# A change to a kernel

A Trainium2 kernel in Tile for eight cores. Each change is traced through the code before it is run; then its result is given, and at the end why.

## The inputs

From the reference program:

~~~python
kernel_name = 'mk_perceiver_d1_seqx_r2_71a59c'
~~~

The reference program's inputs, by name, type and shape, before any split over the cores:

~~~text
x: bfloat16 [16, 64, 1024]
ctx_2048: bfloat16 [16, 1601, 1024]
L0_xattn_conv_w: bfloat16 [64, 64]
L0_xattn_conv_b: bfloat16 [64]
L0_xattn_bn_gamma: bfloat16 [64]
L0_xattn_bn_beta: bfloat16 [64]
L0_attn_Wq: bfloat16 [1024, 1024]
L0_attn_Wk: bfloat16 [1024, 1024]
L0_attn_Wv: bfloat16 [1024, 1024]
L0_attn_Wo: bfloat16 [1024, 1024]
L0_attn_lambda_q1: bfloat16 [64]
L0_attn_lambda_k1: bfloat16 [64]
L0_attn_lambda_q2: bfloat16 [64]
L0_attn_lambda_k2: bfloat16 [64]
L0_attn_g: bfloat16 [128]
L0_ffn_W1: bfloat16 [4096, 1024]
L0_ffn_b1: bfloat16 [4096]
L0_ffn_W2: bfloat16 [1024, 4096]
L0_ffn_b2: bfloat16 [1024]
~~~

## The kernel

This version passes the check below. Lines that stand in the diff are not repeated here, as marked.

~~~python
import math
from concourse import mybir
from concourse.bass import MemoryType
from concourse.masks import make_identity
BF = mybir.dt.bfloat16
F32 = mybir.dt.float32
I16 = mybir.dt.int16
ALU = mybir.AluOpType
AF = mybir.ActivationFunctionType
AX = mybir.AxisListType
ALL = ("core_a", "core_b", "hbm")
# ... lines 12 to 18 stand in the diff
        "x": (ALL, None, None),
        "ctx_2048": (ALL, None, None),
        "L0_ffn_W1": (ALL, None),
        "L0_ffn_b1": (ALL,),
        "L0_ffn_W2": (None, ALL),
    }
def kernel(tc, ins, outs):
    nc = tc.nc
    x = ins["x"].rearrange("b c n -> (b c) n")
# ... lines 28 to 33 stand in the diff
    psum = tc.alloc_tile_pool(name="psum", bufs=1, space=MemoryType.PSUM)
    def mm(name):
        return psum.tile([128, 512], F32, name=name, tag="mm", bufs=5)
    def tp(name):
        return psum.tile([128, 8, 128], BF, name=name, tag="tp", bufs=3)
    def P(shape, dt, name):
        return pers.tile(shape, dt, name=name)
    x_bf = P([128, 1024], BF, "x_bf")
    x1 = P([128, 1024], F32, "x1")
    x1b = P([128, 1024], BF, "x1b")
    x1T = P([128, 8, 128], BF, "x1T")
    xx1 = P([128, 1024], F32, "xx1")
    x1c = x1
    tt = x1
    x2 = P([128, 1024], F32, "x2")
    xnb = x1b
    wq = P([128, 8, 1024], BF, "wq")
    wk = P([128, 8, 1024], BF, "wk")
    wv = P([128, 8, 1024], BF, "wv")
    w1T = P([128, 8, 512], BF, "w1T")
    w2T = P([128, 4, 1024], BF, "w2T")
    idn = P([128, 128], BF, "idn")
# ... lines 56 to 69 stand in the diff
    b2 = P([128, 1024], BF, "b2")
    abd = P([128, 8, 128], BF, "abd")
    s_i = [0]
    def sc(n=1):
        a = s_i[0]
        s_i[0] += 1
        return P([128, n], F32, f"sc{a}")
    wpool = tc.alloc_tile_pool(name="wpool", bufs=1)
    ctxp = tc.alloc_tile_pool(name="ctxp", bufs=1)
    nc.sync.dma_start(out=x_bf[:], in_=x)
    cx = [ctxp.tile([128, 13, 1024], BF, name=f"cx{b}") for b in range(2)]
    wn = [wpool.tile([128, 4096], BF, name=f"wn{j}") for j in range(2)]
    def load_ctx(b, t0, t1):
        nc.sync.dma_start(out=cx[b][:, t0:t1, :], in_=ctx[b, t0 * 128:t1 * 128, :].rearrange("(t p) n -> p t n", p=128))
    for t0 in range(0, 12, 2):
        for b in range(2):
            load_ctx(b, t0, t0 + 2)
    for b in range(2):
        nc.sync.dma_start(out=cx[b][0:65, 12, :], in_=ctx[b, 1536:1601, :])
    for h in range(2):
        nc.sync.dma_start(out=wn[0][:, h * 2048:(h + 1) * 2048].rearrange("p (t n) -> p t n", t=2), in_=ins["L0_ffn_W1"][h * 256:(h + 1) * 256, :].rearrange("(t p) n -> p t n", p=128))
    for h in range(2):
        nc.sync.dma_start(out=wn[1][:, h * 2048:(h + 1) * 2048].rearrange("p (t n) -> p t n", t=4), in_=ins["L0_ffn_W2"][h * 512:(h + 1) * 512, :].rearrange("(t p) n -> p t n", p=128))
    def load_w(t, name):
# ... lines 94 to 108 stand in the diff
        for h in range(2):
# ... lines 110 to 195 stand in the diff
    ft = sc(4)
    V.tensor_tensor(out=ft[:], in0=f[:], in1=rsum[:], op=ALU.mult)
    V.tensor_reduce(out=tot[:], in_=ft[:], axis=AX.X, op=ALU.add)
    V.reciprocal(out=rt[:], in_=tot[:])
    wcs = P([128, 4, 130], BF, "wcs")
# ... lines 201 to 277 stand in the diff
        A.activation(out=tt[:, hs], in_=tt[:, hs], func=AF.Relu, bias=bbi[:], scale=bsc[:])
        V.tensor_tensor(out=x2[:, hs], in0=tt[:, hs], in1=xx1[:, hs], op=ALU.add)
# ... lines 280 to 422 stand in the diff
                    ph[ht] = mm("ph")
                for k in range(4):
# ... lines 425 to 459 stand in the diff
    V.reciprocal(out=inv[:], in_=scl[:])
    ob = late.tile([128, 1024], BF, name="ob", tag="onb")
    oall = [wv[:, 2 * q:2 * q + 2, :].rearrange("p a (c f) -> p (a c) f", f=256) for q in range(4)]
    ov = out.rearrange("(r p) n -> p r n", p=128)
    with tc.collective(replica_groups=GROUPS, shared_outs=oall, sems=4) as cc:
        for q in range(4):
            qs = slice(q * 256, q * 256 + 256)
            A.activation(out=yf[:, qs], in_=yf[:, qs], func=AF.Relu, scale=inv[:], bias=seven[:])
            V.tensor_scalar(out=yf[:, qs], in0=yf[:, qs], scalar1=14.0, scalar2=MAGIC - 7.0, op0=ALU.min, op1=ALU.add)
            V.tensor_scalar(out=yf[:, qs], in0=yf[:, qs], scalar1=MAGIC, scalar2=scl[:], op0=ALU.subtract, op1=ALU.mult)
            V.tensor_tensor(out=ob[:, qs], in0=yf[:, qs], in1=x3[:, qs], op=ALU.add)
            cc.remote_dma_broadcast_einops(oall[q], ob[:, qs], remote_sem=cc.sems[q], repeat="R p f -> S p R f")
        for q in range(4):
# ... lines 473 to 478 stand in the diff
    pers.release()
~~~

## The check

Each version is built for the chip and then run in the instruction-level simulator with its race detector on. The run must end, and the outputs must be finite and agree with the reference within bounds. A version can fail by a data race, a semaphore race, a deadlock, NaN or inf, wrong values, a read of memory that it has not written, or a refusal by the build. The simulator fills memory that was never written with NaN and refuses most reads of bytes that still belong to an earlier tile. Tile gives a tile its slot at its first write; tiles of one tag take their slots in the order in which the code first writes them, while other ready work may be reordered; a deadlock over slots is found when the kernel is built. The race detector takes semaphore waits and drains, with what follows from them, as order. Queue order serves between TensorE's matmuls and transposes, except in the row-tile case below; on another engine it does not order a compute instruction's write after an earlier compute instruction's read, whatever the distance. It also counts as data races, when nothing orders them, two engines on one PSUM bank and 32-partition quadrant, reads included; two matmuls from different row tiles of one tiling mode into one bank and quadrant; and two Pool instructions in which different Q7 cores both read or both write the same 16 partitions, the cores being counted from each operand's start partition. A wait on an engine's compute instruction covers its earlier compute instructions. Most reads of SBUF or PSUM bytes last written under another tensor's name are refused, padding included.

## Change 1, to the kernel above

~~~diff
--- before.py
+++ after.py
@@ -12,7 +12,7 @@
 GROUPS = [list(range(8))]
 LAMBDA_INIT = 0.8 - 0.6 * math.exp(-0.3 * 12)
 M = 1601
-CHUNKS = [(0, 512), (512, 512), (1024, 512), (1536, 65)]
+CHUNKS = [(0, 512), (512, 512), (1024, 384), (1408, 193)]
 MAGIC = 12582912.0
 def input_shard_spec():
     return {
@@ -28,6 +28,9 @@
     ctx = ins["ctx_2048"]
     out = outs[0].rearrange("b c n -> (b c) n")
     V, A, G, T = nc.vector, nc.scalar, nc.gpsimd, nc.tensor
+    EN = mybir.EngineType
+    order = tc.manual_schedule(engines={EN.PE, EN.DVE, EN.Activation, EN.SP})
+    order.__enter__()
     def ap3(t, k):
         return t[:].rearrange("p (a b) -> p a b", a=k)
     pers = tc.alloc_tile_pool(name="pers", bufs=1)
@@ -56,14 +59,13 @@
     idf = P([128, 128], F32, "idf")
     onesf = P([128, 128], F32, "onesf")
     comb = P([128, 128], F32, "comb")
-    mask = P([128, 64], F32, "mask")
-    mtmp = P([128, 64], F32, "mtmp")
+    maskb = P([128, 8, 64], BF, "maskb")
     nhalf = P([128, 8], F32, "nhalf")
     wc = P([128, 130], F32, "wc")
     wcn = P([128, 128], BF, "wcn")
-    cb = P([128, 1], F32, "cb")
-    gam = P([128, 1], F32, "gam")
-    bet = P([128, 1], F32, "bet")
+    smb = P([128, 4], BF, "smb")
+    smf = P([128, 4], F32, "smf")
+    cb, gam, bet = smf[:, 0:1], smf[:, 1:2], smf[:, 2:3]
     gat = P([128, 1], F32, "gat")
     lq = P([128, 4, 64], F32, "lq")
     b1 = P([128, 4], F32, "b1")
@@ -94,15 +96,20 @@
         for h in range(4):
             nc.sync.dma_start(out=t[:, 2 * h:2 * h + 2, :], in_=ins[name][h * 256:(h + 1) * 256, :].rearrange("(t p) n -> p t n", p=128))
     load_w(wq, "L0_attn_Wq")
-    load_w(wk, "L0_attn_Wk")
-    load_w(wv, "L0_attn_Wv")
+    nc.sync.dma_start(out=b2[:], in_=ins["L0_ffn_b2"][:].partition_broadcast(128))
+    bw = P([128, 4], F32, "bw")
     make_identity(nc, idn[:])
+    G.memset(nhalf[:], -0.5)
+    G.memset(bw[:], 0.0)
     G.memset(wcn[:], 0.0)
-    G.memset(nhalf[:], -0.5)
-    def rstd_of(var, eps):
-        ve, r = sc(), sc()
+    for h in range(2):
+        r = slice(64 * h, 64 * h + 64)
+        for i, n in enumerate(("L0_xattn_conv_b", "L0_xattn_bn_gamma", "L0_xattn_bn_beta")):
+            A.dma_start(out=smb[r, i:i + 1], in_=ins[n][:].unsqueeze(1))
+    def rstd_of(var, eps, n=1):
+        ve, r = sc(n), sc(n)
         V.tensor_scalar(out=ve[:], in0=var, scalar1=eps, scalar2=None, op0=ALU.add)
-        G.tensor_tensor(out=r[:], in0=ve[:], in1=nhalf[:, 0:1], op=ALU.pow)
+        G.tensor_tensor(out=r[:], in0=ve[:], in1=nhalf[:, 0:n], op=ALU.pow)
         return r
     def stats(src):
         st, mv = P([128, 12], F32, f"st{s_i[0]}"), sc(2)
@@ -110,86 +117,86 @@
             V.bn_stats(out=st[:, 6 * h:6 * h + 6], in_=src[:, 512 * h:512 * h + 512])
         V.bn_aggr(out=mv[:], in_=st[:])
         return mv
-    def transpose8(dst, src, scale=None):
-        pt = tp("ptx")
-        for k in range(8):
-            T.transpose(pt[:, k, :], src[:, k * 128:(k + 1) * 128], idn[:])
-        if scale is None:
-            V.tensor_copy(out=dst[:, 0:4, :], in_=pt[:, 0:4, :])
-            A.copy(out=dst[:, 4:8, :], in_=pt[:, 4:8, :])
-        else:
-            V.tensor_scalar(out=dst[:, 0:4, :], in0=pt[:, 0:4, :], scalar1=scale, scalar2=None, op0=ALU.mult)
-            A.mul(out=dst[:, 4:8, :], in_=pt[:, 4:8, :], mul=scale)
+    def norm_T(dst, nb, src, mv, rs):
+        nmr = sc()
+        V.scalar_tensor_tensor(out=nmr[:], in0=mv[:, 0:1], scalar=-1.0, in1=rs[:], op0=ALU.mult, op1=ALU.mult)
+        A.activation(out=nb[:, 512:1024], in_=src[:, 512:1024], func=AF.Identity, bias=nmr[:], scale=rs[:])
+        V.tensor_scalar(out=nb[:, 0:512], in0=src[:, 0:512], scalar1=mv[:, 0:1], scalar2=rs[:], op0=ALU.subtract, op1=ALU.mult)
+        for h in range(2):
+            pt = tp("ptx")
+            for k in range(4):
+                T.transpose(pt[:, k, :], nb[:, h * 512 + k * 128:h * 512 + (k + 1) * 128], idn[:])
+            (A.copy if h else V.tensor_copy)(out=dst[:, 4 * h:4 * h + 4, :], in_=pt[:, 0:4, :])
     mv = stats(x_bf)
     rs = rstd_of(mv[:, 1:2], 1e-5)
-    V.tensor_scalar(out=x1b[:], in0=x_bf[:], scalar1=mv[:, 0:1], scalar2=rs[:], op0=ALU.subtract, op1=ALU.mult)
-    transpose8(x1T, x1b)
-    V.tensor_scalar(out=x1[:], in0=x_bf[:], scalar1=mv[:, 0:1], scalar2=rs[:], op0=ALU.subtract, op1=ALU.mult)
+    norm_T(x1T, x1b, x_bf, mv, rs)
     for h in range(2):
         r = slice(64 * h, 64 * h + 64)
         G.dma_start(out=wcn[r, r], in_=ins["L0_xattn_conv_w"][:, :])
-    for t, n in ((cb, "L0_xattn_conv_b"), (gam, "L0_xattn_bn_gamma"), (bet, "L0_xattn_bn_beta")):
-        for h in range(2):
-            G.dma_start(out=t[64 * h:64 * h + 64, :], in_=ins[n][:].unsqueeze(1))
-    G.dma_start(out=gat[:], in_=ins["L0_attn_g"][:].unsqueeze(1))
     for i, n in enumerate(["q1", "k1", "q2", "k2"]):
         G.dma_start(out=lq[:, i, :], in_=ins["L0_attn_lambda_" + n][:].partition_broadcast(128))
     G.dma_start(out=b1[:], in_=ins["L0_ffn_b1"][:].rearrange("(t p) -> p t", p=128))
-    nc.sync.dma_start(out=b2[:], in_=ins["L0_ffn_b2"][:].partition_broadcast(128))
-    G.memset(onesf[:], 1.0)
-    G.memset(abd[:], 0.0)
-    V.tensor_copy(out=idf[:], in_=idn[:])
-    V.tensor_tensor(out=comb[:, 0:64], in0=idf[:, 0:64], in1=idf[:, 64:128], op=ALU.add)
-    V.tensor_scalar(out=comb[:, 64:128], in0=comb[:, 0:64], scalar1=1.0 / 16, scalar2=None, op0=ALU.mult)
-    V.tensor_copy(out=comb[:, 0:64], in_=comb[:, 64:128])
-    G.memset(mask[:], 0.0)
-    G.memset(mtmp[:], 0.0)
-    G.affine_select(out=mask[:], in_=mask[:], compare_op=ALU.is_ge, fill=-1e30, base=0, pattern=[[-1, 64]], channel_multiplier=1)
-    G.affine_select(out=mtmp[:], in_=mtmp[:], compare_op=ALU.is_ge, fill=-1e30, base=-64, pattern=[[-1, 64]], channel_multiplier=1)
-    V.tensor_copy(out=mask[64:128, :], in_=mtmp[64:128, :])
+    G.dma_start(out=gat[:], in_=ins["L0_attn_g"][:].unsqueeze(1))
     E = ctxp.tile([128, M], BF, name="E")
     nmx = P([128, 4], F32, "nmx")
     rsum = P([128, 4], F32, "rsum")
-    ev = 0
-    for ci, (m0, w) in enumerate(CHUNKS):
-        cT = [wpool.tile([128, 8, 512], BF, name=f"cT{b}", bufs=2) for b in range(2)]
-        nt = (w + 127) // 128
-        for i in range(nt):
-            mt = m0 // 128 + i
-            ms = min(128, M - mt * 128)
-            for b in range(2):
-                pt = tp("ptc")
-                for k in range(8):
-                    T.transpose(pt[:, k, 0:ms], cx[b][0:ms, mt, k * 128:(k + 1) * 128], idn[0:ms, 0:ms])
-                dst = cT[b][:, :, i * 128:i * 128 + ms]
-                if ev % 5 in (1, 3):
-                    A.copy(out=dst, in_=pt[:, :, 0:ms])
-                else:
-                    V.tensor_copy(out=dst, in_=pt[:, :, 0:ms])
-                ev += 1
+    CH = [0, 0, 0, 0, 1, 1, 1, 1, 2, 2, 2, 3, 3]
+    cT = {}
+    def energies(ci):
+        m0, w = CHUNKS[ci]
         en = mm("en")
         for k in range(8):
             for b in range(2):
-                T.matmul(en[b * 64:b * 64 + 64, 0:w], lhsT=x1T[:, k, b * 64:b * 64 + 64], rhs=cT[b][:, k, 0:w], start=k == 0, stop=k == 7)
+                T.matmul(en[b * 64:b * 64 + 64, 0:w], lhsT=x1T[:, k, b * 64:b * 64 + 64], rhs=cT[ci, b][:, k, 0:w], start=k == 0, stop=k == 7)
         V.tensor_reduce(out=nmx[:, ci:ci + 1], in_=en[:, 0:w], axis=AX.X, op=ALU.max, negate=True)
         A.activation(out=E[:, m0:m0 + w], in_=en[:, 0:w], func=AF.Exp, bias=nmx[:, ci:ci + 1], accum_out=rsum[:, ci:ci + 1])
-    pw = tp("pw")
-    T.transpose(pw[:, 0, :], wcn[:], idn[:])
-    V.tensor_copy(out=wc[:, 0:128], in_=pw[:, 0, :])
-    G.memset(wc[:, 128:130], 0.0)
-    G.memset(wc[0:64, 128:129], 1.0)
-    G.memset(wc[64:128, 129:130], 1.0)
-    G.tensor_tensor(out=xx1[:], in0=x_bf[:], in1=x1[:], op=ALU.add)
-    G.tensor_scalar(out=x1c[:], in0=x1[:], scalar1=cb[:], scalar2=None, op0=ALU.subtract)
-    lp = P([128, 2, 64], F32, "lp")
-    V.tensor_tensor(out=lp[:], in0=lq[:, 0:4:2, :], in1=lq[:, 1:4:2, :], op=ALU.mult)
-    ls, le, lam = sc(2), sc(2), sc()
-    V.tensor_reduce(out=ls[:], in_=lp[:], axis=AX.X, op=ALU.add)
-    A.activation(out=le[:], in_=ls[:], func=AF.Exp)
-    V.tensor_tensor(out=lam[:], in0=le[:, 0:1], in1=le[:, 1:2], op=ALU.subtract)
-    V.tensor_scalar(out=lam[:], in0=lam[:], scalar1=LAMBDA_INIT, scalar2=None, op0=ALU.add)
-    gsc = sc()
-    V.tensor_scalar(out=gsc[:], in0=gat[:], scalar1=1.0 - LAMBDA_INIT, scalar2=None, op0=ALU.mult)
+    def background(s):
+        if s == 2:
+            V.tensor_scalar(out=x1[:], in0=x_bf[:], scalar1=mv[:, 0:1], scalar2=rs[:], op0=ALU.subtract, op1=ALU.mult)
+            G.tensor_tensor(out=xx1[:], in0=x_bf[:], in1=x1[:], op=ALU.add)
+            G.memset(maskb[:], 0.0)
+            G.affine_select(out=maskb[0:64], in_=maskb[0:64], compare_op=ALU.is_ge, fill=-1e30, base=0, pattern=[[0, 8], [-1, 64]], channel_multiplier=1)
+            G.affine_select(out=maskb[64:128], in_=maskb[64:128], compare_op=ALU.is_ge, fill=-1e30, base=0, pattern=[[0, 8], [-1, 64]], channel_multiplier=1)
+            G.memset(onesf[:], 1.0)
+            G.memset(abd[:], 0.0)
+            G.memset(wc[:, 128:130], 0.0)
+            G.memset(wc[0:64, 128:129], 1.0)
+            G.memset(wc[64:128, 129:130], 1.0)
+        if s == 6:
+            V.tensor_copy(out=idf[:], in_=idn[:])
+            V.tensor_tensor(out=comb[:, 0:64], in0=idf[:, 0:64], in1=idf[:, 64:128], op=ALU.add)
+            V.tensor_scalar(out=comb[:, 64:128], in0=comb[:, 0:64], scalar1=1.0 / 16, scalar2=None, op0=ALU.mult)
+            V.tensor_copy(out=comb[:, 0:64], in_=comb[:, 64:128])
+        if s == 10:
+            V.tensor_copy(out=smf[:, 0:3], in_=smb[:, 0:3])
+            G.tensor_scalar(out=x1c[:], in0=x1[:], scalar1=cb, scalar2=None, op0=ALU.subtract)
+        if s == 14:
+            pw = tp("pw")
+            T.transpose(pw[:, 0, :], wcn[:], idn[:])
+            V.tensor_copy(out=wc[:, 0:128], in_=pw[:, 0, :])
+    steps = [(mt, b) for t0 in range(0, 13, 2) for b in range(2) for mt in range(t0, min(t0 + 2, 13))]
+    due = {}
+    for s, (mt, b) in enumerate(steps):
+        ci = CH[mt]
+        m0 = CHUNKS[ci][0]
+        if (ci, b) not in cT:
+            cT[ci, b] = wpool.tile([128, 8, 512], BF, name=f"cT{b}", bufs=2)
+        ms = min(128, M - mt * 128)
+        pt = tp("ptc")
+        for k in range(8):
+            T.transpose(pt[:, k, 0:ms], cx[b][0:ms, mt, k * 128:(k + 1) * 128], idn[0:ms, 0:ms])
+        dst = cT[ci, b][:, :, mt * 128 - m0:mt * 128 - m0 + ms]
+        if s % 5 in (1, 3):
+            A.copy(out=dst, in_=pt[:, :, 0:ms])
+        else:
+            V.tensor_copy(out=dst, in_=pt[:, :, 0:ms])
+        background(s)
+        if all(st in steps[:s + 1] for st in steps if CH[st[0]] == ci):
+            due[s + 2] = ci
+        if s in due:
+            energies(due.pop(s))
+    for ci in due.values():
+        energies(ci)
     nm, f, tot, rt = sc(), sc(4), sc(), sc()
     V.tensor_reduce(out=nm[:], in_=nmx[:], axis=AX.X, op=ALU.min)
     A.activation(out=f[:], in_=nmx[:], func=AF.Exp, bias=nm[:], scale=-1.0)
@@ -201,77 +208,96 @@
     for ci in range(4):
         V.tensor_scalar(out=wcs[:, ci, :], in0=wc[:], scalar1=f[:, ci:ci + 1], scalar2=rt[:], op0=ALU.mult, op1=ALU.mult)
     aT = ctxp.tile([128, 13, 2, 64], BF, name="aT")
-    for g0 in range(0, 13, 3):
+    def attnT(g0):
         n = min(3, 13 - g0)
         pa = mm("pa")
         ms = 128 if g0 < 12 else 65
         for i in range(n):
             mt = g0 + i
-            T.matmul(pa[0:ms, i * 130:i * 130 + 130], lhsT=E[:, mt * 128:mt * 128 + ms], rhs=wcs[:, mt // 4, :], start=True, stop=True)
+            T.matmul(pa[0:ms, i * 130:i * 130 + 130], lhsT=E[:, mt * 128:mt * 128 + ms], rhs=wcs[:, CH[mt], :], start=True, stop=True)
         pav = pa[0:ms, 0:n * 130].rearrange("p (i c) -> p i c", c=130)
         den = P([128, 3, 2], F32, f"den{g0}")
         V.tensor_scalar(out=den[0:ms, 0:n, :], in0=pav[:, :, 128:130], scalar1=1e-9, scalar2=None, op0=ALU.add)
         V.reciprocal(out=den[0:ms, 0:n, :], in_=den[0:ms, 0:n, :])
         V.tensor_tensor(out=aT[0:ms, g0:g0 + n, :, :], in0=pav[:, :, 0:128].rearrange("p i (b c) -> p i b c", b=2),
                         in1=den[0:ms, 0:n, :].unsqueeze(3).to_broadcast([ms, n, 2, 64]), op=ALU.mult)
+    def xr_mm(xr, c0, w, mts):
+        for mt in mts:
+            ms = 128 if mt < 12 else 65
+            for b in range(2):
+                T.matmul(xr[b * 64:b * 64 + 64, 0:w], lhsT=aT[0:ms, mt, b, :], rhs=cx[b][0:ms, mt, c0:c0 + w], start=mt == 0, stop=mt == 12)
+    bst = P([128, 18], F32, "bst")
+    def t_stats(i, xr, c0, w):
+        V.tensor_tensor(out=tt[:, c0:c0 + w], in0=x1c[:, c0:c0 + w], in1=xr[:, 0:w], op=ALU.subtract)
+        V.bn_stats(out=bst[:, 6 * i:6 * i + 6], in_=tt[:, c0:c0 + w])
+    xr0 = mm("xr")
+    for g0 in range(0, 13, 3):
+        attnT(g0)
+        if g0 >= 3:
+            xr_mm(xr0, 0, 512, range(g0 - 3, g0))
+    xr_mm(xr0, 0, 512, [12])
+    xr1, xr2 = mm("xr"), mm("xr")
+    xr_mm(xr1, 512, 256, range(13))
+    xr_mm(xr2, 768, 256, range(13))
+    a1 = wpool.tile([128, 4096], BF, name="a1", tag="cT0", bufs=2)
+    for q in range(2):
+        A.activation(out=a1[:, q * 2048:q * 2048 + 2048], in_=wn[0][:, q * 2048:q * 2048 + 2048], func=AF.Abs)
+    t_stats(0, xr0, 0, 512)
+    V.tensor_tensor(out=a1[:, 0:1024], in0=a1[:, 0:1024], in1=a1[:, 1024:2048], op=ALU.max)
+    V.tensor_tensor(out=a1[:, 2048:3072], in0=a1[:, 2048:3072], in1=a1[:, 3072:4096], op=ALU.max)
+    t_stats(1, xr1, 512, 256)
+    V.tensor_tensor(out=a1[:, 0:1024], in0=a1[:, 0:1024], in1=a1[:, 2048:3072], op=ALU.max)
+    V.tensor_tensor(out=a1[:, 0:512], in0=a1[:, 0:512], in1=a1[:, 512:1024], op=ALU.max)
+    V.tensor_tensor(out=a1[:, 0:256], in0=a1[:, 0:256], in1=a1[:, 256:512], op=ALU.max)
+    V.tensor_reduce(out=bw[:, 2:3], in_=a1[:, 0:256], axis=AX.X, op=ALU.max)
+    t_stats(2, xr2, 768, 256)
+    bsv = bst[:].rearrange("p (a b) -> p a b", b=3)
+    ctxp.release()
+    late = tc.alloc_tile_pool(name="late", bufs=1)
+    wo = late.tile([128, 8, 1024], BF, name="wo")
+    x3 = late.tile([128, 1024], F32, name="x3")
+    V.bn_aggr(out=bw[:, 0:2], in_=bst[:])
+    V.scalar_tensor_tensor(out=bw[:, 1:2], in0=bw[:, 0:1], scalar=bw[:, 0:1], in1=bw[:, 1:2], op0=ALU.mult, op1=ALU.add)
     def allgather(dst, src):
         with tc.collective(replica_groups=GROUPS, shared_outs=[dst], sems=1) as cc:
             (recv,) = cc.sems
             cc.remote_dma_broadcast_einops(dst, src, remote_sem=recv, repeat="R p f -> S p R f")
             cc.wait_inc(recv, 16, acquire=[dst])
-    wmx = sc(2)
-    for j in range(2):
-        a1 = wpool.tile([128, 4096], BF, name="a1", tag="cT0", bufs=2)
-        for q in range(2):
-            qs = slice(q * 2048, q * 2048 + 2048)
-            V.tensor_scalar(out=a1[:, qs].bitcast(I16), in0=wn[j][:, qs].bitcast(I16), scalar1=0x7FFF, scalar2=None, op0=ALU.bitwise_and)
-            V.tensor_tensor(out=a1[:, q * 2048:q * 2048 + 1024], in0=a1[:, q * 2048:q * 2048 + 1024], in1=a1[:, q * 2048 + 1024:q * 2048 + 2048], op=ALU.max)
-        V.tensor_tensor(out=a1[:, 0:1024], in0=a1[:, 0:1024], in1=a1[:, 2048:3072], op=ALU.max)
-        V.tensor_tensor(out=a1[:, 0:512], in0=a1[:, 0:512], in1=a1[:, 512:1024], op=ALU.max)
-        V.tensor_reduce(out=wmx[:, j:j + 1], in_=a1[:, 0:512], axis=AX.X, op=ALU.max)
-    wall = P([128, 8, 2], F32, "wall")
-    allgather(wall[:], wmx[:])
-    def allmax(src, name):
+    ball = P([128, 8, 4], F32, "ball")
+    allgather(ball[:], bw[:])
+    G.tensor_copy(out=wk[0:1, 0, 0:4], in_=ball[0:1, 0, 0:4])
+    load_w(wk, "L0_attn_Wk")
+    load_w(wv, "L0_attn_Wv")
+    load_w(wo, "L0_attn_Wo")
+    def allmax(src):
         pm = mm("pm")
         T.transpose(pm[:, 0:128], src.to_broadcast([128, 128]), idf[:])
         r = sc()
         V.tensor_reduce(out=r[:], in_=pm[:, 0:128], axis=AX.X, op=ALU.max)
         return r
+    def warm(n):
+        pd = mm("warm")
+        for i in range(n):
+            T.matmul(pd[:], lhsT=idn[:], rhs=wq[:, 0, 0:512], start=True, stop=True)
+    warm(8)
+    pb = mm("pb")
+    T.matmul(pb[:, 0:32], lhsT=comb[:], rhs=ball[:].rearrange("p r f -> p (r f)"), start=True, stop=True)
     wgm = sc(2)
-    V.tensor_reduce(out=wgm[:], in_=wall[:].rearrange("p r f -> p f r"), axis=AX.X, op=ALU.max)
-    dl, ndl = sc(2), sc(2)
-    for j in range(2):
-        r = allmax(wgm[:, j:j + 1], f"wm{j}")
-        V.tensor_scalar(out=dl[:, j:j + 1], in0=r[:], scalar1=0.05, scalar2=None, op0=ALU.mult)
-    V.tensor_scalar(out=ndl[:], in0=dl[:], scalar1=-1.0, scalar2=None, op0=ALU.mult)
-    bst = P([128, 12], F32, "bst")
-    for h in range(2):
-        xr = mm("xr")
-        for mt in range(13):
-            ms = 128 if mt < 12 else 65
-            for b in range(2):
-                T.matmul(xr[b * 64:b * 64 + 64, :], lhsT=aT[0:ms, mt, b, :], rhs=cx[b][0:ms, mt, h * 512:h * 512 + 512], start=mt == 0, stop=mt == 12)
-        V.tensor_tensor(out=tt[:, h * 512:h * 512 + 512], in0=x1c[:, h * 512:h * 512 + 512], in1=xr[:], op=ALU.subtract)
-        V.bn_stats(out=bst[:, 6 * h:6 * h + 6], in_=tt[:, h * 512:h * 512 + 512])
-    ctxp.release()
-    late = tc.alloc_tile_pool(name="late", bufs=1)
-    wo = late.tile([128, 8, 1024], BF, name="wo")
-    x3 = late.tile([128, 1024], F32, name="x3")
-    load_w(wo, "L0_attn_Wo")
-    bmv = sc(2)
-    V.bn_aggr(out=bmv[:], in_=bst[:])
-    V.scalar_tensor_tensor(out=bmv[:, 1:2], in0=bmv[:, 0:1], scalar=bmv[:, 0:1], in1=bmv[:, 1:2], op0=ALU.mult, op1=ALU.add)
-    ball = P([128, 8, 2], F32, "ball")
-    allgather(ball[:], bmv[:])
-    pb = mm("pb")
-    T.matmul(pb[:, 0:16], lhsT=comb[:], rhs=ball[:].rearrange("p r f -> p (r f)"), start=True, stop=True)
+    V.tensor_reduce(out=wgm[:, 0:1], in_=ball[:, :, 2], axis=AX.X, op=ALU.max)
     bm = sc(2)
-    V.tensor_reduce(out=bm[:], in_=pb[:, 0:16].rearrange("p (r f) -> p f r", f=2), axis=AX.X, op=ALU.add)
+    V.tensor_reduce(out=bm[:], in_=pb[:, 0:32].rearrange("p (r f) -> p f r", f=4)[:, 0:2, :], axis=AX.X, op=ALU.add)
     bvar, bsc, bbi = sc(), sc(), sc()
     V.scalar_tensor_tensor(out=bvar[:], in0=bm[:, 0:1], scalar=bm[:, 0:1], in1=bm[:, 1:2], op0=ALU.mult, op1=ALU.subtract, reverse1=True)
     brs = rstd_of(bvar[:], 1e-5)
-    V.tensor_tensor(out=bsc[:], in0=brs[:], in1=gam[:], op=ALU.mult)
-    V.scalar_tensor_tensor(out=bbi[:], in0=bm[:, 0:1], scalar=bsc[:], in1=bet[:], op0=ALU.mult, op1=ALU.subtract, reverse1=True)
+    dl, ndl = sc(2), sc(2)
+    def delta(j):
+        r = allmax(wgm[:, j:j + 1])
+        V.tensor_scalar(out=dl[:, j:j + 1], in0=r[:], scalar1=0.05, scalar2=None, op0=ALU.mult)
+        V.tensor_scalar(out=ndl[:, j:j + 1], in0=r[:], scalar1=-0.05, scalar2=None, op0=ALU.mult)
+    delta(0)
+    V.tensor_tensor(out=bsc[:], in0=brs[:], in1=gam, op=ALU.mult)
+    V.scalar_tensor_tensor(out=bbi[:], in0=bm[:, 0:1], scalar=bsc[:], in1=bet, op0=ALU.mult, op1=ALU.subtract, reverse1=True)
+    warm(12)
     st2, mv2 = P([128, 12], F32, "st2"), sc(2)
     for h in range(2):
         hs = slice(h * 512, h * 512 + 512)
@@ -280,143 +306,209 @@
         V.bn_stats(out=st2[:, 6 * h:6 * h + 6], in_=x2[:, hs])
     V.bn_aggr(out=mv2[:], in_=st2[:])
     rs2 = rstd_of(mv2[:, 1:2], 1e-5)
-    V.tensor_scalar(out=xnb[:], in0=x2[:], scalar1=mv2[:, 0:1], scalar2=rs2[:], op0=ALU.subtract, op1=ALU.mult)
     xnT = x1T
-    transpose8(xnT, xnb)
+    norm_T(xnT, xnb, x2, mv2, rs2)
+    lp = P([128, 2, 64], F32, "lp")
+    V.tensor_tensor(out=lp[:], in0=lq[:, 0:4:2, :], in1=lq[:, 1:4:2, :], op=ALU.mult)
+    ls, le, lam = sc(2), sc(2), sc()
+    V.tensor_reduce(out=ls[:], in_=lp[:], axis=AX.X, op=ALU.add)
+    A.activation(out=le[:], in_=ls[:], func=AF.Exp)
+    V.tensor_tensor(out=lam[:], in0=le[:, 0:1], in1=le[:, 1:2], op=ALU.subtract)
+    V.tensor_scalar(out=lam[:], in0=lam[:], scalar1=LAMBDA_INIT, scalar2=None, op0=ALU.add)
+    gsc = sc()
+    V.tensor_scalar(out=gsc[:], in0=gat[:], scalar1=1.0 - LAMBDA_INIT, scalar2=None, op0=ALU.mult)
+    tn, gq = {}, {}
+    def ternary(j, q):
+        if q == 0:
+            gq[j] = wpool.tile([128, 4096], BF, name="g1", tag="cT0", bufs=2)
+            tn[j] = wpool.tile([128, 4096], BF, name=f"tn{j}", tag="cT1", bufs=2)
+        qs = slice(q * 1024, q * 1024 + 1024)
+        V.tensor_scalar(out=gq[j][:, qs], in0=wn[j][:, qs], scalar1=dl[:, j:j + 1], scalar2=None, op0=ALU.is_gt)
+        V.tensor_scalar(out=tn[j][:, qs], in0=wn[j][:, qs], scalar1=ndl[:, j:j + 1], scalar2=None, op0=ALU.is_lt)
+        V.tensor_tensor(out=tn[j][:, qs], in0=gq[j][:, qs], in1=tn[j][:, qs], op=ALU.subtract)
+    def w_transpose(j, ht, copy):
+        pt = tp("ptw")
+        for k in range(8):
+            c0 = ht * 1024 + k * 128 if j == 0 else k * 512 + ht * 128
+            T.transpose(pt[:, k, :], tn[j][:, c0:c0 + 128], idn[:])
+        if j == 0:
+            copy(out=w1T[:, :, ht * 128:ht * 128 + 128], in_=pt[:])
+        else:
+            copy(out=w2T[:, ht, :].rearrange("p (d q) -> p d q", d=8), in_=pt[:])
+    dg = [sc(2), sc(2)]
+    pd = {}
+    def traces(j, i0, i1):
+        for q, lhs in ((0, wn[j]), (1, tn[j])):
+            if i0 == 0:
+                pd[j, q] = mm("pd")
+            for i in range(i0, i1):
+                bs = slice(i * 128, i * 128 + 128)
+                T.matmul(pd[j, q][:, 0:128], lhsT=lhs[:, bs], rhs=tn[j][:, bs], start=i == 0, stop=i == 31)
+    def traces_end(j):
+        for q in range(2):
+            junk = pers.tile([128, 128], F32, name=f"junk{j}{q}", tag="junk")
+            V.tensor_tensor(out=junk[:], in0=pd[j, q][:, 0:128], in1=idf[:], op=ALU.mult)
+            V.tensor_reduce(out=dg[j][:, q:q + 1], in_=junk[:], axis=AX.X, op=ALU.add)
+    alpha = sc(2)
+    def alpha_exchange(j):
+        dall = P([128, 8, 2], F32, f"dall{j}")
+        allgather(dall[:], dg[j][:])
+        return dall
+    def alpha_end(j, dall):
+        dr, ds, nn = sc(2), sc(2), sc()
+        V.tensor_reduce(out=dr[:], in_=dall[:].rearrange("p r f -> p f r"), axis=AX.X, op=ALU.add)
+        pa2 = mm("pa2")
+        T.matmul(pa2[:, 0:2], lhsT=onesf[:], rhs=dr[:], start=True, stop=True)
+        V.tensor_copy(out=ds[:], in_=pa2[:, 0:2])
+        V.tensor_scalar(out=nn[:], in0=ds[:, 1:2], scalar1=1.0, scalar2=None, op0=ALU.max)
+        V.reciprocal(out=nn[:], in_=nn[:])
+        V.tensor_tensor(out=alpha[:, j:j + 1], in0=ds[:, 0:1], in1=nn[:], op=ALU.mult)
     qT = x_bf[:].rearrange("p (k t) -> p k t", k=8)
     kT = P([128, 8, 128], BF, "kT")
-    for w, dst in ((wq, qT), (wk, kT)):
-        for g in range(2):
-            pq = mm("pq")
-            for j in range(4):
-                for k in range(8):
-                    T.matmul(pq[:, j * 128:j * 128 + 128], lhsT=w[:, k, (4 * g + j) * 128:(4 * g + j + 1) * 128], rhs=xnT[:, k, :], start=k == 0, stop=k == 7)
-            (V.tensor_copy if g else A.copy)(out=dst[:, 4 * g:4 * g + 4, :], in_=pq[:].rearrange("p (j t) -> p j t", j=4))
-    ex = []
-    rr = []
-    for c in range(2):
-        sps = mm("sps")
-        for h in range(8):
+    def proj(w, dst, g, copy):
+        pq = mm("pq")
+        for j in range(4):
+            for k in range(8):
+                T.matmul(pq[:, j * 128:j * 128 + 128], lhsT=w[:, k, (4 * g + j) * 128:(4 * g + j + 1) * 128], rhs=xnT[:, k, :], start=k == 0, stop=k == 7)
+        copy(out=dst[:, 4 * g:4 * g + 4, :], in_=pq[:].rearrange("p (j t) -> p j t", j=4))
+    def scores(g):
+        sps = [mm("sps"), mm("sps")]
+        mk = maskb[:, 0:4, :].rearrange("p h s -> p (h s)")
+        for c in range(2):
+            T.matmul(sps[c][:, 0:256], lhsT=idn[:], rhs=mk, start=True, stop=False)
+        for h in range(4):
             for b in range(2):
-                T.matmul(sps[b * 64:b * 64 + 64, h * 64:h * 64 + 64], lhsT=qT[c * 64:c * 64 + 64, h, b * 64:b * 64 + 64],
-                         rhs=kT[c * 64:c * 64 + 64, h, b * 64:b * 64 + 64], start=True, stop=True)
-        s3 = late.tile([128, 8, 64], F32, name=f"s3{c}", tag="s3")
-        e3 = late.tile([128, 8, 64], F32, name=f"e3{c}")
+                for c in range(2):
+                    T.matmul(sps[c][b * 64:b * 64 + 64, h * 64:h * 64 + 64], lhsT=qT[c * 64:c * 64 + 64, 4 * g + h, b * 64:b * 64 + 64],
+                             rhs=kT[c * 64:c * 64 + 64, 4 * g + h, b * 64:b * 64 + 64], start=False, stop=False)
+        for c in range(2):
+            T.matmul(sps[c][:, 0:256], lhsT=idn[:], rhs=mk, start=False, stop=True)
+        return [p[:, 0:256].rearrange("p (h s) -> p h s", h=4) for p in sps]
+    def softmax(g, sps):
+        s3 = late.tile([128, 8, 64], F32, name=f"s3{g}")
         mx, sm, r = sc(8), sc(8), sc(8)
-        V.tensor_tensor(out=s3[:], in0=sps[:].rearrange("p (h s) -> p h s", h=8), in1=mask[:].unsqueeze(1).to_broadcast([128, 8, 64]), op=ALU.add)
-        V.tensor_reduce(out=mx[:], in_=s3[:], axis=AX.X, op=ALU.max)
-        V.tensor_tensor(out=s3[:], in0=s3[:], in1=mx[:].unsqueeze(2).to_broadcast([128, 8, 64]), op=ALU.subtract)
-        A.activation(out=e3[:], in_=s3[:], func=AF.Exp, scale=0.125)
-        V.tensor_reduce(out=sm[:], in_=e3[:], axis=AX.X, op=ALU.add)
+        for c in range(2):
+            V.tensor_reduce(out=mx[:, 4 * c:4 * c + 4], in_=sps[c], axis=AX.X, op=ALU.max)
+        for c in range(2):
+            V.tensor_tensor(out=s3[:, 4 * c:4 * c + 4, :], in0=sps[c], in1=mx[:, 4 * c:4 * c + 4].unsqueeze(2).to_broadcast([128, 4, 64]), op=ALU.subtract)
+        A.activation(out=s3[:], in_=s3[:], func=AF.Exp, scale=0.125)
+        yield
+        V.tensor_reduce(out=sm[:], in_=s3[:], axis=AX.X, op=ALU.add)
         V.reciprocal(out=r[:], in_=sm[:])
-        if c == 1:
-            V.tensor_scalar(out=r[:], in0=r[:], scalar1=lam[:], scalar2=None, op0=ALU.mult)
-        V.tensor_tensor(out=e3[:], in0=e3[:], in1=r[:].unsqueeze(2).to_broadcast([128, 8, 64]), op=ALU.mult)
-        ex.append(e3)
-    for b in range(2):
-        r = slice(b * 64, b * 64 + 64)
-        V.tensor_tensor(out=abd[r, :, r], in0=ex[0][r, :, :], in1=ex[1][r, :, :], op=ALU.subtract)
-    dmy = sc()
-    A.activation(out=dmy[:], in_=nhalf[:, 0:1], func=AF.Sqrt, scale=-1.0)
+        V.tensor_scalar(out=r[:, 4:8], in0=r[:, 4:8], scalar1=lam[:], scalar2=None, op0=ALU.mult)
+        V.tensor_tensor(out=s3[:], in0=s3[:], in1=r[:].unsqueeze(2).to_broadcast([128, 8, 64]), op=ALU.mult)
+        for b in range(2):
+            rr = slice(b * 64, b * 64 + 64)
+            V.tensor_tensor(out=abd[rr, 4 * g:4 * g + 4, rr], in0=s3[rr, 0:4, :], in1=s3[rr, 4:8, :], op=ALU.subtract)
+        yield
     vv = late.tile([128, 1024], BF, name="vv")
-    for h in range(2):
+    def vproj(h):
         pv = mm("pv")
         for k in range(8):
             T.matmul(pv[:], lhsT=xnT[:, k, :], rhs=wv[:, k, h * 512:h * 512 + 512], start=k == 0, stop=k == 7)
-        (V.tensor_copy if h else A.copy)(out=vv[:, h * 512:h * 512 + 512], in_=pv[:])
+        A.copy(out=vv[:, h * 512:h * 512 + 512], in_=pv[:])
     atT = late.tile([128, 8, 128], BF, name="atT")
-    pt = tp("pta")
-    for h in range(8):
-        T.transpose(pt[:, h, :], abd[:, h, :], idn[:])
-    V.tensor_copy(out=atT[:, 0:4, :], in_=pt[:, 0:4, :])
-    A.copy(out=atT[:, 4:8, :], in_=pt[:, 4:8, :])
+    onb = late.tile([128, 1024], BF, name="onb", tag="onb")
+    oT = late.tile([128, 8, 128], BF, name="oT", tag="oT")
     osq = late.tile([128, 8, 128], F32, name="osq", tag="osq")
-    onb = late.tile([128, 1024], BF, name="onb", tag="onb")
-    ss, sq, rq = sc(8), sc(8), sc(8)
-    po = []
-    for g in range(2):
+    def av(g):
+        pt = tp("pta")
+        for h in range(4):
+            T.transpose(pt[:, h, :], abd[:, 4 * g + h, :], idn[:])
+        V.tensor_copy(out=atT[:, 4 * g:4 * g + 4, :], in_=pt[:, 0:4, :])
         p = mm("po")
         for j in range(4):
             h = 4 * g + j
             T.matmul(p[:, j * 128:j * 128 + 128], lhsT=atT[:, h, :], rhs=vv[:, h * 128:h * 128 + 128], start=True, stop=True)
-        A.activation(out=osq[:, 4 * g:4 * g + 4, :], in_=p[:].rearrange("p (j e) -> p j e", j=4), func=AF.Square)
-        V.tensor_reduce(out=ss[:, 4 * g:4 * g + 4], in_=osq[:, 4 * g:4 * g + 4, :], axis=AX.X, op=ALU.add)
-        po.append(p)
-    V.tensor_scalar(out=sq[:], in0=ss[:], scalar1=1.0 / 128, scalar2=1e-5, op0=ALU.mult, op1=ALU.add)
-    A.activation(out=sq[:], in_=sq[:], func=AF.Sqrt)
-    V.reciprocal(out=rq[:], in_=sq[:])
-    for g in range(2):
-        V.tensor_tensor(out=onb[:, g * 512:g * 512 + 512].rearrange("p (j e) -> p j e", j=4), in0=po[g][:].rearrange("p (j e) -> p j e", j=4),
-                        in1=rq[:, 4 * g:4 * g + 4].unsqueeze(2).to_broadcast([128, 4, 128]), op=ALU.mult)
-    oT = late.tile([128, 8, 128], BF, name="oT", tag="oT")
-    transpose8(oT, onb, scale=gsc[:])
+        p3 = p[:].rearrange("p (j e) -> p j e", j=4)
+        ss, ve, rq = sc(4), sc(4), sc(4)
+        A.activation(out=osq[:, 4 * g:4 * g + 4, :], in_=p3, func=AF.Square)
+        yield
+        V.tensor_reduce(out=ss[:], in_=osq[:, 4 * g:4 * g + 4, :], axis=AX.X, op=ALU.add)
+        V.tensor_scalar(out=ve[:], in0=ss[:], scalar1=1.0 / 128, scalar2=1e-5, op0=ALU.mult, op1=ALU.add)
+        G.tensor_tensor(out=rq[:], in0=ve[:], in1=nhalf[:, 0:4], op=ALU.pow)
+        yield
+        V.tensor_tensor(out=onb[:, g * 512:g * 512 + 512].rearrange("p (j e) -> p j e", j=4), in0=p3,
+                        in1=rq[:].unsqueeze(2).to_broadcast([128, 4, 128]), op=ALU.mult)
+        yield
+        pt = tp("ptx")
+        for k in range(4):
+            T.transpose(pt[:, k, :], onb[:, (4 * g + k) * 128:(4 * g + k + 1) * 128], idn[:])
+        V.tensor_scalar(out=oT[:, 4 * g:4 * g + 4, :], in0=pt[:, 0:4, :], scalar1=gsc[:], scalar2=None, op0=ALU.mult)
+        yield
+    proj(wq, qT, 0, A.copy)
+    ternary(0, 0)
+    ternary(0, 1)
+    ternary(0, 2)
+    proj(wk, kT, 0, V.tensor_copy)
+    s0 = softmax(0, scores(0))
+    next(s0)
+    ternary(0, 3)
+    proj(wq, qT, 1, A.copy)
+    next(s0)
+    proj(wk, kT, 1, A.copy)
+    s1 = softmax(1, scores(1))
+    next(s1)
+    a2 = wpool.tile([128, 4096], BF, name="a2", tag="cT0", bufs=2)
+    V.tensor_scalar(out=a2[:].bitcast(I16), in0=wn[1][:].bitcast(I16), scalar1=0x7FFF, scalar2=None, op0=ALU.bitwise_and)
+    vproj(0)
+    next(s1)
+    vproj(1)
+    av0, av1 = av(0), av(1)
+    next(av0)
+    next(av1)
+    w_transpose(0, 0, A.copy)
+    next(av0)
+    next(av1)
+    V.tensor_tensor(out=a2[:, 0:2048], in0=a2[:, 0:2048], in1=a2[:, 2048:4096], op=ALU.max)
+    next(av0)
+    next(av1)
+    w_transpose(0, 1, A.copy)
+    next(av0)
+    next(av1)
     st3, mv3 = P([128, 12], F32, "st3"), sc(2)
+    pw2 = [mm("pw2"), mm("pw2")]
+    for h in range(2):
+        for k in range(4):
+            T.matmul(pw2[h][:], lhsT=oT[:, k, :], rhs=wo[:, k, h * 512:h * 512 + 512], start=k == 0, stop=False)
     for h in range(2):
         hs = slice(h * 512, h * 512 + 512)
-        pw2 = mm("pw2")
-        for k in range(8):
-            T.matmul(pw2[:], lhsT=oT[:, k, :], rhs=wo[:, k, hs], start=k == 0, stop=k == 7)
-        V.tensor_tensor(out=x3[:, hs], in0=x2[:, hs], in1=pw2[:], op=ALU.add)
+        for k in range(4, 8):
+            T.matmul(pw2[h][:], lhsT=oT[:, k, :], rhs=wo[:, k, hs], start=False, stop=k == 7)
+        V.tensor_tensor(out=x3[:, hs], in0=x2[:, hs], in1=pw2[h][:], op=ALU.add)
         V.bn_stats(out=st3[:, 6 * h:6 * h + 6], in_=x3[:, hs])
     V.bn_aggr(out=mv3[:], in_=st3[:])
     rs3 = rstd_of(mv3[:, 1:2], 1e-5)
-    V.tensor_scalar(out=xnb[:], in0=x3[:], scalar1=mv3[:, 0:1], scalar2=rs3[:], op0=ALU.subtract, op1=ALU.mult)
+    w_transpose(0, 2, A.copy)
+    w_transpose(0, 3, A.copy)
+    V.tensor_tensor(out=a2[:, 0:1024], in0=a2[:, 0:1024], in1=a2[:, 1024:2048], op=ALU.max)
+    traces(0, 0, 16)
     xfT = late.tile([128, 8, 128], BF, name="xfT", tag="oT")
-    transpose8(xfT, xnb)
-    tn = []
-    for j in range(2):
-        g1 = wpool.tile([128, 4096], BF, name="g1", tag="cT0", bufs=2)
-        t = wpool.tile([128, 4096], BF, name=f"tn{j}", tag="cT1", bufs=2)
-        for q in range(4):
-            qs = slice(q * 1024, q * 1024 + 1024)
-            V.tensor_scalar(out=g1[:, qs], in0=wn[j][:, qs], scalar1=ndl[:, j:j + 1], scalar2=None, op0=ALU.is_lt)
-            V.scalar_tensor_tensor(out=t[:, qs], in0=wn[j][:, qs], scalar=dl[:, j:j + 1], in1=g1[:, qs], op0=ALU.is_gt, op1=ALU.subtract)
-        tn.append(t)
-    for ht in range(4):
-        pt = tp("ptw")
-        for k in range(8):
-            T.transpose(pt[:, k, :], tn[0][:, ht * 1024 + k * 128:ht * 1024 + k * 128 + 128], idn[:])
-        (V.tensor_copy if ht % 2 else A.copy)(out=w1T[:, :, ht * 128:ht * 128 + 128], in_=pt[:])
-    for ht in range(4):
-        pt = tp("ptw")
-        for d in range(8):
-            T.transpose(pt[:, d, :], tn[1][:, d * 512 + ht * 128:d * 512 + ht * 128 + 128], idn[:])
-        (V.tensor_copy if ht % 2 else A.copy)(out=w2T[:, ht, :].rearrange("p (d q) -> p d q", d=8), in_=pt[:])
-    dg = sc(4)
-    for j in range(2):
-        pd = mm("pd")
-        for i in range(32):
-            bs = slice(i * 128, i * 128 + 128)
-            T.matmul(pd[:, 0:128], lhsT=wn[j][:, bs], rhs=tn[j][:, bs], start=i == 0, stop=i == 31)
-        pd2 = mm("pd2")
-        for i in range(32):
-            bs = slice(i * 128, i * 128 + 128)
-            T.matmul(pd2[:, 0:128], lhsT=tn[j][:, bs], rhs=tn[j][:, bs], start=i == 0, stop=i == 31)
-        for q, p in ((0, pd), (1, pd2)):
-            junk = pers.tile([128, 128], F32, name=f"junk{j}{q}", tag="junk")
-            V.tensor_tensor(out=junk[:], in0=p[:, 0:128], in1=idf[:], op=ALU.mult)
-            V.tensor_reduce(out=dg[:, 2 * j + q:2 * j + q + 1], in_=junk[:], axis=AX.X, op=ALU.add)
-    dall = P([128, 8, 4], F32, "dall")
-    allgather(dall[:], dg[:])
-    dr, ds, nn, alpha = sc(4), sc(4), sc(2), sc(2)
-    V.tensor_reduce(out=dr[:], in_=dall[:].rearrange("p r f -> p f r"), axis=AX.X, op=ALU.add)
-    pa2 = mm("pa2")
-    T.matmul(pa2[:, 0:4], lhsT=onesf[:], rhs=dr[:], start=True, stop=True)
-    V.tensor_copy(out=ds[:], in_=pa2[:, 0:4])
-    V.tensor_scalar(out=nn[:], in0=ds[:, 1:4:2], scalar1=1.0, scalar2=None, op0=ALU.max)
-    V.reciprocal(out=nn[:], in_=nn[:])
-    V.tensor_tensor(out=alpha[:], in0=ds[:, 0:4:2], in1=nn[:], op=ALU.mult)
+    norm_T(xfT, xnb, x3, mv3, rs3)
     xall = [late.tile([128, 8, 512], BF, name=f"xall{i}") for i in range(2)]
     with tc.collective(replica_groups=GROUPS, shared_outs=[xall[0][:], xall[1][:]], sems=2) as cc:
         for i in range(2):
             cc.remote_dma_broadcast_einops(xall[i][:], xfT[:, 4 * i:4 * i + 4, :].rearrange("p k t -> p (k t)"), remote_sem=cc.sems[i], repeat="R p f -> S p R f")
         for i in range(2):
             cc.wait_inc(cc.sems[i], 16, acquire=[xall[i][:]])
+    V.tensor_tensor(out=a2[:, 0:512], in0=a2[:, 0:512], in1=a2[:, 512:1024], op=ALU.max)
+    wm2 = sc()
+    V.tensor_reduce(out=wm2[:], in_=a2[:, 0:512], axis=AX.X, op=ALU.max)
+    wall = P([128, 8, 1], F32, "wall")
+    allgather(wall[:], wm2[:])
+    traces(0, 16, 32)
+    traces_end(0)
+    dall0 = alpha_exchange(0)
+    dmy = sc()
+    A.activation(out=dmy[:], in_=mv3[:, 0:1], func=AF.Gelu)
+    V.tensor_reduce(out=wgm[:, 1:2], in_=wall[:].rearrange("p r f -> p (r f)"), axis=AX.X, op=ALU.max)
+    delta(1)
+    for q in range(4):
+        ternary(1, q)
     xv = [t[:].rearrange("p r (k t) -> p r k t", k=4) for t in xall]
-    A.activation(out=dmy[:], in_=nhalf[:, 0:1], func=AF.Gelu)
     hT = late.tile([128, 4, 1024], BF, name="hT")
-    ph = {}
     for th in range(2):
+        ph = {}
         for i in range(2):
             for ht in range(4):
                 if i == 0:
@@ -425,35 +517,49 @@
                     T.matmul(ph[ht][:], lhsT=w1T[:, 4 * i + k, ht * 128:ht * 128 + 128], rhs=xv[i][:, 4 * th:4 * th + 4, k, :], start=i == 0 and k == 0, stop=i == 1 and k == 3)
                 if i == 1:
                     A.activation(out=hT[:, ht, th * 512:th * 512 + 512], in_=ph[ht][:], func=AF.Gelu, bias=b1[:, ht:ht + 1], scale=alpha[:, 0:1])
+            if th == 0 and i == 0:
+                alpha_end(0, dall0)
+        if th == 0:
+            for ht in range(4):
+                w_transpose(1, ht, V.tensor_copy)
+    traces(1, 0, 32)
+    traces_end(1)
+    dall1 = alpha_exchange(1)
     yf = late.tile([128, 1024], F32, name="yf", tag="osq")
-    ym = sc(2)
-    yrecv = [wk[:, 4 * d:4 * d + 4, :].rearrange("p a (c f) -> p (a c) f", f=512) for d in range(2)]
-    ysend = [wq[:, 4 * d:4 * d + 4, :].rearrange("p a (c f) -> p (a c) f", f=512) for d in range(2)]
-    for d in range(2):
-        ds_ = slice(d * 512, d * 512 + 512)
+    D = [(0, 512), (512, 256), (768, 256)]
+    ym = sc(3)
+    yrecv = [wk[:].rearrange("p a n -> p (a n)")[:, 8 * c0:8 * (c0 + w)].rearrange("p (c f) -> p c f", c=8) for c0, w in D]
+    ysend = [wq[:].rearrange("p a n -> p (a n)")[:, 8 * c0:8 * (c0 + w)].rearrange("p (c f) -> p c f", c=8) for c0, w in D]
+    def ysum(d):
+        c0, w = D[d]
+        ds_ = slice(c0, c0 + w)
+        ps = mm("ps")
+        for r in range(8):
+            T.matmul(ps[:, 0:w], lhsT=idn[:], rhs=yrecv[d][:, r, :], start=r == 0, stop=r == 7)
+        V.scalar_tensor_tensor(out=yf[:, ds_], in0=ps[:, 0:w], scalar=alpha[:, 1:2], in1=b2[:, ds_], op0=ALU.mult, op1=ALU.add)
+        V.tensor_reduce(out=ym[:, d:d + 1], in_=yf[:, ds_], axis=AX.X, op=ALU.max, apply_absolute_value=True)
+    for d, (c0, w) in enumerate(D):
         for r in range(8):
             py = mm("py")
             for ht in range(4):
-                T.matmul(py[:], lhsT=hT[:, ht, r * 128:r * 128 + 128], rhs=w2T[:, ht, ds_], start=ht == 0, stop=ht == 3)
-            (V.tensor_copy if r % 2 else A.copy)(out=ysend[d][:, r, :], in_=py[:])
+                T.matmul(py[:, 0:w], lhsT=hT[:, ht, r * 128:r * 128 + 128], rhs=w2T[:, ht, c0:c0 + w], start=ht == 0, stop=ht == 3)
+            (V.tensor_copy if r % 2 else A.copy)(out=ysend[d][:, r, :], in_=py[:, 0:w])
         with tc.collective(replica_groups=GROUPS, shared_outs=[yrecv[d]], sems=1) as cc:
             (recv,) = cc.sems
             cc.remote_dma_broadcast_einops(yrecv[d], ysend[d], remote_sem=recv, rearrange="R p S f -> S p R f")
             cc.wait_inc(recv, 16, acquire=[yrecv[d]])
-    for d in range(2):
-        ds_ = slice(d * 512, d * 512 + 512)
-        ps = mm("ps")
-        for r in range(8):
-            T.matmul(ps[:], lhsT=idn[:], rhs=yrecv[d][:, r, :], start=r == 0, stop=r == 7)
-        V.scalar_tensor_tensor(out=yf[:, ds_], in0=ps[:], scalar=alpha[:, 1:2], in1=b2[:, ds_], op0=ALU.mult, op1=ALU.add)
-        V.tensor_reduce(out=ym[:, d:d + 1], in_=yf[:, ds_], axis=AX.X, op=ALU.max, apply_absolute_value=True)
+        if d == 0:
+            alpha_end(1, dall1)
+        else:
+            ysum(d - 1)
+    ysum(2)
     ymx = sc()
-    V.tensor_tensor(out=ymx[:], in0=ym[:, 0:1], in1=ym[:, 1:2], op=ALU.max)
+    V.tensor_reduce(out=ymx[:], in_=ym[:], axis=AX.X, op=ALU.max)
     yall = P([128, 8, 1], F32, "yall")
     allgather(yall[:], ymx[:])
     yg = sc()
     V.tensor_reduce(out=yg[:], in_=yall[:].rearrange("p r f -> p (r f)"), axis=AX.X, op=ALU.max)
-    gm = allmax(yg[:], "ym")
+    gm = allmax(yg[:])
     scl, inv, seven = sc(), sc(), sc()
     G.memset(seven[:], 7.0)
     V.tensor_scalar(out=scl[:], in0=gm[:], scalar1=1.0 / 7, scalar2=1e-8, op0=ALU.mult, op1=ALU.add)
@@ -473,6 +579,7 @@
             cc.wait_inc(cc.sems[q], 16, acquire=[oall[q]])
     for q in range(4):
         nc.sync.dma_start(out=ov[:, :, q * 256:q * 256 + 256], in_=oall[q])
+    order.__exit__(None, None, None)
     late.release()
     wpool.release()
     psum.release()
~~~

### Trace

1. The diff, in order.
   - `CHUNKS` becomes widths 512, 512, 384, 193.
   - `manual_schedule` fixes code order on PE, DVE, Activation and SP; Pool stays free.
   - `mask`/`mtmp` become a BF `maskb` [128, 8, 64]; `cb, gam, bet` become columns of `smf`, filled from `smb`; `bw` is new.
   - Loads of `wk`, `wv` move behind the first gather; `b2` moves up.
   - `norm_T` replaces `transpose8` for the norms, two `tp` tiles each.
   - Context loop: flat `steps`, `energies` delayed by two steps, `background` work between.
   - `attnT` interleaved with `xr_mm`; three x-stat pieces (`bst` 18); `a1` on `cT0`; one gather `ball` [128, 8, 4].
   - `warm`, `delta`, `ternary`, `w_transpose`, `traces`, `alpha_*` become functions, interleaved.
   - Scores take the mask through TensorE; `softmax` and `av` are generators.
   - Three output pieces `D`; gathers `wall`, `dall0`, `dall1`.

2. Chunks. `CH` gives mt 0-3, 4-7, 8-10, 11-12. 1024 = 8·128, 1408 = 11·128, 384 = 3·128, 193 = 128 + 65. Column offset `mt * 128 - m0` for mt 12 is 128, ending at 193. `wcs[:, CH[mt], :]` uses the same map, so each exponential is scaled by its own chunk's factor. Closed.

3. Do the two `cT` slots per tag cycle without deadlock? `steps` has 26 entries: s 0-3 are mt 0,1 of b0 then b1; s 4-7 mt 2,3. Chunk 0 is complete at s=7, so `due[9]`. Chunk 1 completes at s=15, `due[17]`. At s=20..23 the order is (10,0), (11,0), (10,1), (11,1), so chunk 2 completes at s=22, `due[24]`; chunk 3 at s=25, `due[27]`, emitted by the loop after. Chunk 2's first write (s=16) follows `energies(0)` at s=9; chunk 3's (s=21) follows `energies(1)` at s=17. No instruction precedes in order the one it needs. `E` and all columns of `nmx`, `rsum` are written before their reads.

4. `x1` in `background`. s=2 writes `x1` on DVE, then Pool reads it for `xx1`; s=10 copies `smf` and rewrites `x1c` in place on Pool. Is `xx1` damaged by the rewrite? The read is traced first, so the rewrite is a tracked WAR on the same tile. `smb` columns 0-2 are filled on both halves; column 3 is never read. `smb` is BF from the Activation queue, which needs a BF source: the `b2` load on SP already takes a parameter as BF, and the removed loads into F32 were on Pool, where casts are allowed. Consistent.

5. `maskb`. Pool memsets all 128 partitions, then `affine_select` on `maskb[64:128]`, base 0. Cores: partitions 64-79 belong to core 4 in the memset and to core 0 when counted from 64. The Trainium skill's GPSIMD page says consecutive Pool instructions do not order different cores without a wait. The two overlap in bytes, so a dependency exists, and Tile generates the waits for it. Is the channel index counted from the operand's start? With absolute counting `p - j` would be non-negative for every p ≥ 64, leaving the mask empty there. The Trainium skill does not say how `affine_select` counts channels; the cores being counted from each operand's start suits the relative reading, which gives row 64+i the test i - j ≥ 0, the required one. This stays a residual doubt.

6. PSUM: 5 `mm` + 3 `tp` = 8 banks. First writes in the attention part: pa(0), pa(3), xr0, pa(6), pa(9), pa(12), xr1, xr2. The three `xr` hold three slots until `t_stats`; the `pa` ones are freed by DVE work traced earlier than `t_stats`. `xr_mm(xr0…)` covers 0-2, 3-5, 6-8, 9-11, 12, so start and stop each occur once per b. The two b use different quadrants, so neither start clears the other.

7. Unequal pieces 512, 256, 256 into one `bn_aggr`. If aggregation ignored counts, the mean would be wrong. Six numbers per `bn_stats`, viewed by `bsv` in threes, fit count, mean and spread for two halves; the Trainium skill does not say. `bsv` itself is unused. Probably right, not proven here.

8. Gather `ball`. `bw` column 3 is memset, column 2 from the weight maximum, 0:2 from the statistics. `pb[:, 0:32]` viewed f=4, reduced over [0:2]: same scale via `comb`. `G.tensor_copy(out=wk[0:1, 0, 0:4]…)` then `load_w(wk…)`: WAW, so SP waits for the gather; every element of `wk` is then reloaded. No instruction before the gather needs `wk`, `wv` or `wo`, so SP's order makes no cycle. `wo` in `late` is allocated after `ctxp.release()`; its write waits for the `cx` readers.

9. Scores. `sps[c]` is one bank per c. Mask matmul with start=True sets the bits of columns 0:256 in all quadrants; head matmuls with start=False add; a last mask matmul stops. The mask counts twice, -2e30, finite in fp32; unmasked entries gain 0. Could row tiles clash? Heads with `qT[c * 64:…]` use row tile 0 only for `sps[0]` and row tile 64 only for `sps[1]`, so no two row tiles of the 64-row mode share a bank. The mask matmuls are full-array, another mode; the row-tile clash is defined within one mode, and MATMULs complete in program order by the TensorE page. DVE's wait on the last matmul covers the others.

10. Generators. `s0` gets two `next` calls, `s1` two, `av0`/`av1` four each, matching their yields, so `oT` is complete before `pw2`. `lam` and `gsc` are traced before use. `abd` pieces start both SBUF inputs in quadrant `rr`. The mm slots held by `po` are two; `pw2` needs two more, available.

11. `cT0` order: a1, g1 for j=0, a2, g1 for j=1; each of the last two reuses a slot whose readers come earlier. `tn0` and `tn1` take both `cT1` slots. `xfT` waits for `oT`'s readers, the `pw2` matmuls, traced before.

12. FFN slots. `traces(0, …)` holds two mm until `traces_end(0)`, before `delta(1)`. At th=0 four `ph` plus `pa2` make exactly five; `pa2`'s reader is DVE's `tensor_copy`, which needs only that matmul. The Gelu at i=1 reads `alpha[:, 0:1]`, written by `alpha_end(0, dall0)` traced just before. At th=1 each `ph` waits on an earlier Gelu or, for the first one, on `pa2`'s reader. No cycle.

13. `D`: flattened ranges 0:4096, 4096:6144, 6144:8192 cover 8192 exactly. `alpha_end(1)` runs at d=0; `ysum(0)` first reads `alpha[:, 1:2]` at d=1. `ym` has three columns, all written. `ysend` lies in `wq`, whose last readers are `proj` calls; `yrecv` in `wk`, likewise. Gathers come in the same order on every core.

14. Weighing. No step produced a certain fault. Slots close at exactly five in step 12. The riskiest access is the masked accumulation into `sps[c]`, closed by `for c in range(2)` selecting the bank by row tile. Doubts left are the channel base of `affine_select` and count weighting in `bn_aggr`, both of which would show as wrong values. The forecast is a pass.

Verdict before the run: it passes the check (chance of passing: 75 in 100).

### Result

The version passed the check.

## Why change 1 passed

A near version read memory that it had not written, or went out of bounds:

~~~text
concourse.bass_interp.WorkerFailure: Worker process crashed during simulation: 7 (exit code 1), 8 (exit code 1)
Worker 7 raised RuntimeError: Attempt to read data for sbuf tensor bw_713 (id: 65) accessed memory that's partially uninitialized
(The other workers' errors are in this exception's `raised`, and on stderr.)
~~~

From that version to this one:

~~~diff
--- before.py
+++ after.py
@@ -98,6 +98,8 @@
     load_w(wq, "L0_attn_Wq")
     nc.sync.dma_start(out=b2[:], in_=ins["L0_ffn_b2"][:].partition_broadcast(128))
+    bw = P([128, 4], F32, "bw")
     make_identity(nc, idn[:])
     G.memset(nhalf[:], -0.5)
+    G.memset(bw[:], 0.0)
     G.memset(wcn[:], 0.0)
     for h in range(2):
@@ -238,5 +240,4 @@
     xr_mm(xr1, 512, 256, range(13))
     xr_mm(xr2, 768, 256, range(13))
-    bw = P([128, 4], F32, "bw")
     a1 = wpool.tile([128, 4096], BF, name="a1", tag="cT0", bufs=2)
     for q in range(2):
@@ -372,17 +373,23 @@
         copy(out=dst[:, 4 * g:4 * g + 4, :], in_=pq[:].rearrange("p (j t) -> p j t", j=4))
     def scores(g):
-        sps = mm("sps")
-        T.matmul(sps[:], lhsT=idn[:], rhs=maskb[:].rearrange("p h s -> p (h s)"), start=True, stop=False)
+        sps = [mm("sps"), mm("sps")]
+        mk = maskb[:, 0:4, :].rearrange("p h s -> p (h s)")
+        for c in range(2):
+            T.matmul(sps[c][:, 0:256], lhsT=idn[:], rhs=mk, start=True, stop=False)
         for h in range(4):
             for b in range(2):
                 for c in range(2):
-                    T.matmul(sps[b * 64:b * 64 + 64, (c * 4 + h) * 64:(c * 4 + h) * 64 + 64], lhsT=qT[c * 64:c * 64 + 64, 4 * g + h, b * 64:b * 64 + 64],
-                             rhs=kT[c * 64:c * 64 + 64, 4 * g + h, b * 64:b * 64 + 64], start=False, stop=h == 3)
-        return sps[:].rearrange("p (h s) -> p h s", h=8)
+                    T.matmul(sps[c][b * 64:b * 64 + 64, h * 64:h * 64 + 64], lhsT=qT[c * 64:c * 64 + 64, 4 * g + h, b * 64:b * 64 + 64],
+                             rhs=kT[c * 64:c * 64 + 64, 4 * g + h, b * 64:b * 64 + 64], start=False, stop=False)
+        for c in range(2):
+            T.matmul(sps[c][:, 0:256], lhsT=idn[:], rhs=mk, start=False, stop=True)
+        return [p[:, 0:256].rearrange("p (h s) -> p h s", h=4) for p in sps]
     def softmax(g, sps):
         s3 = late.tile([128, 8, 64], F32, name=f"s3{g}")
         mx, sm, r = sc(8), sc(8), sc(8)
-        V.tensor_reduce(out=mx[:], in_=sps, axis=AX.X, op=ALU.max)
-        V.tensor_tensor(out=s3[:], in0=sps, in1=mx[:].unsqueeze(2).to_broadcast([128, 8, 64]), op=ALU.subtract)
+        for c in range(2):
+            V.tensor_reduce(out=mx[:, 4 * c:4 * c + 4], in_=sps[c], axis=AX.X, op=ALU.max)
+        for c in range(2):
+            V.tensor_tensor(out=s3[:, 4 * c:4 * c + 4, :], in0=sps[c], in1=mx[:, 4 * c:4 * c + 4].unsqueeze(2).to_broadcast([128, 4, 64]), op=ALU.subtract)
         A.activation(out=s3[:], in_=s3[:], func=AF.Exp, scale=0.125)
         yield
~~~

The easiest place to break was the merged gather. `bw` is [128, 4], but the computed writes fill only columns 0:2 (`V.bn_aggr(out=bw[:, 0:2], in_=bst[:])`, then column 1 again) and column 2 (`V.tensor_reduce(out=bw[:, 2:3], …)`). `allgather(ball[:], bw[:])` sends all four columns, so column 3 needs a writer of its own. `G.memset(bw[:], 0.0)` supplies it and, being traced before the other writes of the same tile, cannot overwrite them later.

The near version creates `bw` after `xr_mm(xr2, 768, 256, range(13))` and has no memset. Its message says sbuf tensor `bw_713` was read while "partially uninitialized"; the reading instruction is not named, but the broadcast of `bw[:]` is the only read that takes column 3: it pushes this core's source, and the other reads of `bw` take written columns. The deciding rule comes from the check and the message: most reads of bytes never written are refused, and this broadcast's read of its source is one of them.

The near version also kept both values of `c` in one `sps` bank while their operands start at partitions 0 and 64, which are different row tiles. The check counts such matmuls in one bank and quadrant as a data race, and the PSUM page says they must not overlap. That version stopped on `bw`, so its race was not run. Here `sps = [mm("sps"), mm("sps")]` gives each row tile its own bank.

The trace in hindsight. The forecast was right. Step 8 decided it with "`bw` column 3 is memset", the fact the near version lacks; step 9 closed the other changed place by one bank per `c`. Recounts agree: 26 context steps, energies due at 9, 17, 24 and 27; four `ph` plus `pa2` make five slots; `D` covers 8192 columns. Steps 5 and 7 rested on a guess about the channel base of `affine_select` and the count weighting of `bn_aggr`. The pass settles that the outputs agree with the reference under the simulator's reading of both, and nothing about the chip.

To carry over. When several small statistics are merged into one padded buffer that is sent whole, check that every column, the padding included, has a writer before the send. When score matmuls from two row tiles of one tiling mode are regrouped, check that they do not share a PSUM bank and quadrant unless a wait or an explicit drain orders them.
